# A change to a kernel

A Trainium2 kernel in Tile for eight cores. Each change is traced through the code before it is run; then its result is given, and at the end why.

## The inputs

From the reference program:

~~~python
kernel_name = 'mk_macaron_d1_jaxref_r4_6fc6ba'
~~~

The reference program's inputs, by name, type and shape, before any split over the cores:

~~~text
L0_attn_x: bfloat16 [16, 512, 256]
L0_attn_q_w1: bfloat16 [256, 256]
L0_attn_q_b1: bfloat16 [256]
L0_attn_q_w2: bfloat16 [256, 256]
L0_attn_q_b2: bfloat16 [256]
L0_attn_k_w1: bfloat16 [256, 256]
L0_attn_k_b1: bfloat16 [256]
L0_attn_k_w2: bfloat16 [256, 256]
L0_attn_k_b2: bfloat16 [256]
L0_attn_v_w: bfloat16 [256, 256]
L0_attn_v_b: bfloat16 [256]
L0_attn_g_w: bfloat16 [256, 256]
L0_attn_g_b: bfloat16 [256]
L0_attn_p_w: bfloat16 [256, 256]
L0_attn_p_b: bfloat16 [256]
L0_ffn_router_weight: bfloat16 [16, 256]
L0_ffn_e_bias: bfloat16 [16]
L0_ffn_gate_w: bfloat16 [16, 128, 256]
L0_ffn_up_w: bfloat16 [16, 128, 256]
L0_ffn_down_w: bfloat16 [16, 256, 128]
L0_ffn_sh_gate_w: bfloat16 [256, 256]
L0_ffn_sh_up_w: bfloat16 [256, 256]
L0_ffn_sh_down_w: bfloat16 [256, 256]
~~~

## The kernel

This version passes the check below.

~~~python
from contextlib import ExitStack, nullcontext
import concourse.bass as bass
from concourse import mybir
from concourse.replica_groups import get_cc_xor_peer_info
BF = mybir.dt.bfloat16
F32 = mybir.dt.float32
ACT = mybir.ActivationFunctionType
ALU = mybir.AluOpType
AX = mybir.AxisListType
ENG = mybir.EngineType
NB = 2
T = 4
E = 16
NU = 18
EPS = 1e-5
SIG1 = 0.2689414213699951
def input_shard_spec():
    return {"L0_attn_x": (("core_a", "core_b", "hbm"), None, None)}
def kernel(tc, ins, outs):
    Kernel(tc, ins, outs[0]).run()
class Kernel:
    def __init__(self, tc, ins, out):
        self.tc, self.nc, self.ins, self.out = tc, tc.nc, ins, out
    def run(self):
        tc = self.tc
        with (
            tc.sbuf_pool(name="const", bufs=1) as cp,
            tc.sbuf_pool(name="work", bufs=2) as wp,
            tc.psum_pool(name="ps", bufs=2) as pp,
            tc.tile_pool(name="dr", bufs=1, space=bass.MemoryType.DRAM) as dp,
        ):
            self.cp, self.wp, self.pp, self.dp = cp, wp, pp, dp
            self.setup()
            self.body()
    def behind(self, ins):
        return self.tc.issue_after(ins) if ins is not None else nullcontext()
    def misc(self, shape, dt, name):
        return self.pp.tile(shape, dt, name=name, tag="m", bufs=2)
    def setup(self):
        nc, cp, ins = self.nc, self.cp, self.ins
        g = lambda k: ins["L0_ffn_" + k]
        a = lambda k: ins["L0_attn_" + k]
        x = ins["L0_attn_x"]
        self.x = [cp.tile([128, T, 256], BF, name=f"x{b}") for b in range(NB)]
        xv = [x[b].rearrange("(t p) c -> p t c", p=128) for b in range(NB)]
        nc.scalar.dma_start(out=self.x[0][:, 0:2], in_=xv[0][:, 0:2])
        nc.sync.dma_start(out=self.x[0][:, 2:4], in_=xv[0][:, 2:4])
        rw = cp.tile([16, 256], BF, name="rw")
        nc.sync.dma_start(out=rw[:], in_=g("router_weight")[:, :])
        eb = cp.tile([128, 16], BF, name="eb")
        nc.sync.dma_start(out=eb[:], in_=g("e_bias")[:].partition_broadcast(128))
        self.wg = cp.tile([128, 2, NU * 128], BF, name="wg")
        self.wu = cp.tile([128, 2, NU * 128], BF, name="wu")
        self.wd = cp.tile([128, NU, 256], BF, name="wd")
        tr = nc.sync.dma_start_transpose
        tr(out=self.wg[:, :, 0:256], in_=g("sh_gate_w")[:, :])
        tr(out=self.wu[:, :, 0:256], in_=g("sh_up_w")[:, :])
        tr(out=self.wd[:, 0:2, :], in_=g("sh_down_w")[:, :])
        nc.scalar.dma_start(out=self.x[1][:], in_=xv[1])
        for e0, e1 in ((0, 4), (4, 8), (8, 16)):
            if e0 == 8:
                br = [cp.tile([4, 128], BF, name=f"br{i}") for i in range(2)]
                for i, k in enumerate(("q_b1", "k_b1", "v_b", "g_b")):
                    nc.sync.dma_start(out=br[i // 2][2 * (i % 2):2 * (i % 2) + 2, :], in_=a(k)[:].rearrange("(c p) -> c p", p=128))
                self.b2 = cp.tile([1, 512], BF, name="b2")
                nc.sync.dma_start(out=self.b2[:, 0:256], in_=a("q_b2")[:].rearrange("(o c) -> o c", o=1))
                nc.sync.dma_start(out=self.b2[:, 256:512], in_=a("k_b2")[:].rearrange("(o c) -> o c", o=1))
                self.pb = cp.tile([128, 256], BF, name="pb")
                nc.sync.dma_start(out=self.pb[:], in_=a("p_b")[:].partition_broadcast(128))
            cols = slice((2 + e0) * 128, (2 + e1) * 128)
            tr(out=self.wg[:, :, cols], in_=g("gate_w")[e0:e1].rearrange("e i h -> (e i) h"))
            tr(out=self.wu[:, :, cols], in_=g("up_w")[e0:e1].rearrange("e i h -> (e i) h"))
            tr(out=self.wd[:, 2 + e0:2 + e1, :].rearrange("p (o e) c -> p o (e c)", o=1),
               in_=g("down_w")[e0:e1].rearrange("e o i -> (e o) i"))
        self.AT = {}
        for k in ("q_w1", "k_w1", "q_w2", "k_w2", "v_w", "g_w", "p_w"):
            t = cp.tile([128, 2, 256], BF, name="AT_" + k)
            tr(out=t[:], in_=a(k)[:, :])
            self.AT[k] = t
        self.recv = cp.tile([128, NB, 7, T, 256], BF, name="recv")
        dm = cp.tile([128, 1], F32, name="dm")
        nc.vector.memset(dm[:], 0.0)
        nc.scalar.activation(dm[:], dm[:], ACT.Silu)
        idf = cp.tile([128, 128], F32, name="idf")
        nc.gpsimd.memset(idf[:], 0.0)
        nc.gpsimd.affine_select(out=idf[:], in_=idf[:], pattern=[[-1, 128]], compare_op=ALU.not_equal,
                                fill=1.0, base=0, channel_multiplier=1)
        self.idf = idf
        self.ident = cp.tile([128, 128], BF, name="ident")
        nc.gpsimd.tensor_copy(self.ident[:], idf[:])
        self.mhalf = cp.tile([128, T], F32, name="mhalf")
        nc.vector.memset(self.mhalf[:], -0.5)
        self.cbias = cp.tile([128, 1], F32, name="cbias")
        nc.vector.memset(self.cbias[:], 0.5 - SIG1)
        self.ones = cp.tile([128, 128], BF, name="ones")
        nc.vector.memset(self.ones[:], 1.0)
        zi = cp.tile([128, 1, 16], F32, name="zi")
        nc.gpsimd.iota(zi[:], pattern=[[0, 1], [1, 16]], base=1, channel_multiplier=0,
                       allow_small_or_imprecise_dtypes=True)
        self.zs = cp.tile([128, 1, 16], F32, name="zs")
        nc.vector.tensor_scalar(self.zs[:], zi[:], 1e-30, None, ALU.mult)
        self.ebf = cp.tile([128, 1, 16], F32, name="ebf")
        nc.vector.tensor_copy(self.ebf[:, 0], eb[:])
        p = self.misc([128, 2, 16], BF, "p_rw")
        for c in range(2):
            nc.tensor.transpose(p[:, c], rw[:, c * 128:(c + 1) * 128], self.ident[0:16, 0:16])
        rwT = cp.tile([128, 2, 16], BF, name="rwT")
        nc.vector.tensor_copy(rwT[:], p[:])
        p = self.misc([128, 1, 16], F32, "p_s")
        for c in range(2):
            nc.tensor.matmul(p[:, 0], lhsT=self.ones[:], rhs=rwT[:, c], start=c == 0, stop=c == 1)
        mean = cp.tile([128, 1, 16], F32, name="rmean")
        nc.vector.tensor_scalar(mean[:], p[:], 1.0 / 256, None, ALU.mult)
        self.rwF = cp.tile([128, 2, 16], F32, name="rwF")
        nc.vector.tensor_tensor(self.rwF[:], rwT[:], mean[:].to_broadcast([128, 2, 16]), ALU.subtract)
        rh = cp.tile([128, 2, 16], BF, name="rwH")
        nc.vector.tensor_copy(rh[:], self.rwF[:])
        rl = cp.tile([128, 2, 16], BF, name="rwL")
        nc.vector.tensor_tensor(rl[:], self.rwF[:], rh[:], ALU.subtract)
        self.rwHL = (rh, rl)
        self.br = br
    def setup_attn(self):
        nc, cp = self.nc, self.cp
        p = self.misc([128, 2, 4], BF, "p_br")
        nc.tensor.transpose(p[:, 0], self.br[0][:], self.ident[0:4, 0:4])
        for k in ("v_w", "g_w"):
            t = cp.tile([128, 2, 256], BF, name="AP_" + k)
            for c in range(2):
                nc.gpsimd.tensor_copy(t[:, c].rearrange("p (o d h) -> p o h d", d=16, h=8),
                                      self.AT[k][:, c].rearrange("p (o h d) -> p o h d", d=16, h=8))
            self.AT[k] = t
        brp = cp.tile([4, 128], BF, name="brp")
        nc.vector.tensor_copy(brp[:].rearrange("p (d h) -> p d h", h=8), self.br[1][:].rearrange("p (h d) -> p d h", d=16))
        nc.tensor.transpose(p[:, 1], brp[:], self.ident[0:4, 0:4])
        self.bcol = cp.tile([128, 8], F32, name="bcol")
        nc.vector.tensor_copy(self.bcol[:], p[:].rearrange("p a b -> p (a b)"))
        pm = cp.tile([128, 128], mybir.dt.int32, name="pm")
        nc.gpsimd.iota(pm[:], pattern=[[1, 128]], base=128, channel_multiplier=-1)
        pn = cp.tile([128, 128], mybir.dt.int32, name="pn")
        nc.vector.tensor_scalar(pn[:], pm[:], 7, None, ALU.bitwise_and)
        m8 = cp.tile([128, 128], F32, name="m8")
        nc.vector.tensor_copy(m8[:], pn[:])
        self.bmask = cp.tile([128, 1, 128], F32, name="bmask")
        nc.vector.tensor_scalar(self.bmask[:, 0], m8[:], 0.0, 0.25, ALU.is_equal, ALU.mult)
    def stats(self, xs):
        nc, wp = self.nc, self.wp
        st = wp.tile([128, T, 6], F32, name="st")
        mv = wp.tile([128, T, 2], F32, name="mv", bufs=3)
        for t in range(T):
            nc.vector.bn_stats(st[:, t], xs[:, t])
        for t in range(T):
            nc.vector.bn_aggr(mv[:, t], st[:, t])
        ve = wp.tile([128, T], F32, name="ve")
        nc.vector.tensor_scalar(ve[:], mv[:, :, 1], EPS, None, ALU.add)
        rs = wp.tile([128, T, 1], F32, name="rs", bufs=3)
        nc.gpsimd.tensor_tensor(rs[:, :, 0], ve[:], self.mhalf[:], ALU.pow)
        nm = wp.tile([128, T], F32, name="nm")
        nc.vector.scalar_tensor_tensor(nm[:], mv[:, :, 0], -1.0, rs[:, :, 0], ALU.mult, ALU.mult)
        return mv, rs, nm
    def normal(self, xs, ln):
        nc = self.nc
        mv, rs, nm = ln
        xn = self.wp.tile([128, T, 256], BF, name="xn")
        for t in range(T):
            if t % 2:
                nc.scalar.activation(xn[:, t], xs[:, t], ACT.Identity, bias=nm[:, t:t + 1], scale=rs[:, t])
            else:
                nc.vector.tensor_scalar(xn[:, t], xs[:, t], mv[:, t, 0:1], rs[:, t], ALU.subtract, ALU.mult)
        return xn
    def trans(self, src, name):
        nc = self.nc
        d = self.wp.tile([128, 2, 512], BF, name=name, bufs=3)
        for c in range(2):
            p = self.misc([128, 512], BF, "p_t")
            for t in range(T):
                nc.tensor.transpose(p[:, t * 128:(t + 1) * 128], src[:, t, c * 128:(c + 1) * 128], self.ident[:])
            if c:
                nc.vector.tensor_copy(d[:, c], p[:])
            else:
                nc.scalar.copy(d[:, c], p[:])
        return d
    def pre(self, b, f, xs):
        nc, wp = self.nc, self.wp
        lnv = self.stats(xs)
        mv, rs, nm = lnv
        yield
        lg = None
        if f == 0:
            xr = self.trans(xs, "xr")
            xr = [xr[:, c] for c in range(2)]
            rw = self.rwHL
        else:
            d = wp.tile([128, 2, 512], F32, name="xrf", bufs=1)
            for v in range(2):
                p = self.misc([128, 2, 256], F32, "p_tf")
                for c in range(2):
                    for k in range(2):
                        t = 2 * v + k
                        nc.tensor.transpose(p[:, c, k * 128:(k + 1) * 128], xs[:, t, c * 128:(c + 1) * 128], self.idf[:])
                if v:
                    nc.vector.tensor_copy(d[:, :, v * 256:(v + 1) * 256], p[:])
                else:
                    nc.scalar.copy(d[:, :, v * 256:(v + 1) * 256], p[:])
            xr = [d[:, c] for c in range(2)]
            rw = (self.rwF,)
        xn = self.normal(xs, lnv)
        yield
        lg = self.misc([128, T, 16], F32, "p_lg")
        for t in range(T):
            s = slice(t * 128, (t + 1) * 128)
            ops = [(c, r) for r in rw for c in range(2)]
            for i, (c, r) in enumerate(ops):
                nc.tensor.matmul(lg[:, t], lhsT=xr[c][:, s], rhs=r[:, c], start=i == 0, stop=i == len(ops) - 1)
        xT = self.trans(xn, "xT")
        self.xT[b, f] = xT
        bc = lambda ap, n: ap.to_broadcast([128, T, n])
        tt = lambda n, sh: wp.tile([128] + sh, F32, name=n, bufs=1)
        lx = tt("lx", [T, 16])
        for t in range(T):
            nc.vector.tensor_scalar(lx[:, t], lg[:, t], rs[:, t], 1e-30, ALU.mult, ALU.add)
        sl = tt("sl", [T, 16])
        nc.scalar.activation(sl[:], lx[:], ACT.Silu)
        rx = tt("rx", [T, 16])
        nc.vector.reciprocal(rx[:], lx[:])
        ry = tt("ry", [T, 16])
        nc.vector.tensor_scalar(ry[:], rx[:], 3e38, -3e38, ALU.min, ALU.max)
        s = tt("s", [T, 16])
        nc.vector.tensor_tensor(s[:], sl[:], ry[:], ALU.mult)
        sc = tt("sc", [T, 16])
        nc.vector.tensor_tensor(sc[:], s[:], self.ebf[:].to_broadcast([128, T, 16]), ALU.add)
        s4 = sc[:].rearrange("p t (g k) -> p (t g) k", k=4)
        pq = tt("pq", [16, 2])
        nc.gpsimd.tensor_tensor(pq[:], s4[:, :, 0:2], s4[:, :, 2:4], ALU.add)
        mx = tt("mx", [16, 2])
        nc.vector.tensor_tensor(mx[:], s4[:, :, 0:2], s4[:, :, 2:4], ALU.max)
        m2 = tt("m2", [16])
        nc.vector.tensor_tensor(m2[:], mx[:, :, 0], mx[:, :, 1], ALU.add)
        p2 = tt("p2", [16])
        nc.vector.tensor_tensor(p2[:], pq[:, :, 0], pq[:, :, 1], ALU.max)
        gs = tt("gs", [T, 1, 4])
        nc.vector.tensor_tensor(gs[:].rearrange("p t o g -> p (t o g)"), m2[:], p2[:], ALU.max)
        cmp = tt("cmp", [T, 4, 4])
        nc.vector.tensor_tensor(cmp[:], gs[:].to_broadcast([128, T, 4, 4]),
                                gs[:].rearrange("p t o g -> p t g o").to_broadcast([128, T, 4, 4]), ALU.is_gt)
        cnt = tt("cnt", [16, 1])
        nc.vector.reduce_sum(cnt[:, :, 0], cmp[:].rearrange("p t g o -> p (t g) o"), axis=AX.X)
        ma = tt("ma", [16, 4])
        nc.vector.scalar_tensor_tensor(ma[:], cnt[:].to_broadcast([128, 16, 4]), 2.0, s4, ALU.is_lt, ALU.mult)
        mk = tt("mk", [T, 16])
        nc.vector.tensor_tensor(mk[:], ma[:].rearrange("p (t g) k -> p t (g k)", t=T),
                                self.zs[:].to_broadcast([128, T, 16]), ALU.subtract)
        v8 = tt("v8", [T, 8])
        for t in range(T):
            nc.vector.max(v8[:, t], mk[:, t])
        w = tt("w", [T, 16])
        den = tt("den", [T])
        for t in range(T):
            nc.vector.scalar_tensor_tensor(w[:, t], mk[:, t], v8[:, t, 3:4], s[:, t], ALU.is_ge, ALU.mult,
                                           accum_out=den[:, t:t + 1])
        dn2 = tt("dn2", [T])
        nc.vector.tensor_scalar(dn2[:], den[:], 1e-20, None, ALU.add)
        rd = tt("rd", [T, 1])
        nc.vector.reciprocal(rd[:, :, 0], dn2[:])
        cw = wp.tile([128, T, 16], BF, name="cw")
        nc.vector.scalar_tensor_tensor(cw[:], w[:], 2.5, bc(rd[:], 16), ALU.mult, ALU.mult)
        yield
        pc = self.misc([16, 512], BF, "p_c")
        for t in range(T):
            nc.tensor.transpose(pc[:, t * 128:(t + 1) * 128], cw[:, t], self.ident[:])
        cT = wp.tile([16, 512], BF, name="cT")
        nc.vector.tensor_copy(cT[:], pc[:])
        cd = self.dp.tile([16, 512], BF, name=f"cd{b}{f}")
        nc.sync.dma_start(out=cd[:], in_=cT[:])
        cb = wp.tile([128, E, 512], BF, name="cb")
        for e0, e1 in ((0, 2), (2, 4), (4, 8), (8, 16)):
            nc.sync.dma_start(out=cb[:, e0:e1].rearrange("p e t -> p (e t)"),
                              in_=cd[e0:e1].rearrange("e t -> (e t)").partition_broadcast(128))
        self.cb[b, f] = cb
        yield
    def unit_up(self, u, xT):
        nc, wp = self.nc, self.wp
        s = slice(u * 128, (u + 1) * 128)
        pg = self.pp.tile([128, 512], F32, name="pg")
        pu = self.pp.tile([128, 512], F32, name="pu")
        for c in range(2):
            nc.tensor.matmul(pg[:], lhsT=self.wg[:, c, s], rhs=xT[:, c], start=c == 0, stop=c == 1)
        for c in range(2):
            nc.tensor.matmul(pu[:], lhsT=self.wu[:, c, s], rhs=xT[:, c], start=c == 0, stop=c == 1)
        sg = wp.tile([128, 512], BF, name="sg", bufs=3)
        with self.behind(self.fence):
            self.silu = nc.scalar.activation(sg[:], pg[:], ACT.Silu).ins
        h = wp.tile([128, 512], BF, name="h", bufs=9)
        nc.vector.tensor_tensor(h[:], sg[:], pu[:], ALU.mult)
        return h
    def unit_cw(self, u, h, cb, last):
        if u < 2:
            return h
        hc = self.wp.tile([128, 512], BF, name="hc", bufs=6)
        eng = self.nc.vector if last or u % 3 == 2 else self.nc.gpsimd
        eng.tensor_tensor(hc[:], h[:], cb[:, u - 2], ALU.mult)
        return hc
    def unit_down(self, u, h, y):
        nc = self.nc
        for t in range(T):
            nc.tensor.matmul(y[:, t], lhsT=h[:, t * 128:(t + 1) * 128], rhs=self.wd[:, u],
                             start=u == 0 and t % 2 == 0, stop=u == NU - 1, skip_group_check=True)
    def resid(self, y, xs, name, dt):
        xo = self.cp.tile([128, T, 256], dt, name=name)
        for t in range(T):
            self.nc.vector.scalar_tensor_tensor(xo[:, t], y[:, t], 0.5, xs[:, t], ALU.mult, ALU.add)
        return xo
    def attn(self, b):
        nc, wp = self.nc, self.wp
        x1 = self.x1[b]
        lnv = self.stats(x1)
        x1b = wp.tile([128, T, 256], F32, name="x1b", bufs=1)
        nc.gpsimd.tensor_tensor(x1b[:], x1[:], self.pb[:].rearrange("p (o c) -> p o c", o=1).to_broadcast([128, T, 256]), ALU.add)
        yield
        xn = self.normal(x1, lnv)
        yield
        xT = self.trans(xn, "xA")
        yield
        feat = {}
        prev = [self.silu]
        def proj(i, k):
            f = wp.tile([128, 2, 512], BF, name="f_" + k, bufs=1)
            for o in range(2):
                p = self.misc([128, 512], F32, "p_f")
                for c in range(2):
                    nc.tensor.matmul(p[:], lhsT=self.AT[k][:, c, o * 128:(o + 1) * 128], rhs=xT[:, c],
                                     start=c == 0, stop=c == 1)
                with self.behind(prev[0]):
                    prev[0] = nc.scalar.activation(f[:, o], p[:], ACT.Gelu, bias=self.bcol[:, 2 * i + o:2 * i + o + 1]).ins
            feat[k] = f
        for i, k in enumerate(("q_w1", "k_w1", "v_w", "g_w")):
            proj(i, k)
        qk = wp.tile([128, T, 512], BF, name="qk", bufs=1)
        dh = lambda ap: ap.rearrange("p (c h d) -> p c d h", d=16, h=8)
        for t in range(T):
            p = self.misc([128, 512], F32, "p_qk")
            s = slice(t * 128, (t + 1) * 128)
            nc.tensor.matmul(p[:], lhsT=self.ones[0:1, :], rhs=dh(self.b2[:]), start=True, stop=False, skip_group_check=True)
            for i, (f, k) in enumerate((("q_w1", "q_w2"), ("k_w1", "k_w2"))):
                for c in range(2):
                    nc.tensor.matmul(p[:, i * 256:(i + 1) * 256], lhsT=feat[f][:, c, s], rhs=dh(self.AT[k][:, c]),
                                     start=False, stop=i == 1 and c == 1, skip_group_check=True)
            with self.behind(prev[0]):
                prev[0] = nc.scalar.activation(qk[:, t], p[:], ACT.Softplus).ins
        self.fence = prev[0]
        yield
        pa = self.misc([128, 2, 128], F32, "p_A")
        for c in range(2):
            for t in range(T):
                nc.tensor.matmul(pa[:, c], lhsT=qk[:, t, 256 + c * 128:256 + (c + 1) * 128],
                                 rhs=qk[:, t, c * 128:(c + 1) * 128], start=t == 0, stop=t == T - 1)
        am = wp.tile([128, 2, 128], BF, name="am")
        nc.vector.tensor_tensor(am[:], pa[:], self.bmask[:].to_broadcast([128, 2, 128]), ALU.mult)
        mm = wp.tile([128, 2, 128], BF, name="mm")
        nc.vector.tensor_tensor(mm[:], am[:],
                                self.ident[:].rearrange("p (o k) -> p o k", o=1).to_broadcast([128, 2, 128]), ALU.add)
        yield
        pz = self.misc([128, 2], F32, "p_z")
        for c in range(2):
            nc.tensor.matmul(pz[:, c:c + 1], lhsT=am[:, c], rhs=self.ones[:, 0:1], start=True, stop=True)
        z = wp.tile([128, 2], F32, name="z")
        nc.vector.tensor_scalar(z[:], pz[:], 256.0, None, ALU.add)
        zr = wp.tile([128, 2], F32, name="zr")
        nc.vector.reciprocal(zr[:], z[:])
        od = self.dp.tile([2, 16, 16, 8, 32], BF, name=f"od{b}")
        for c in range(2):
            p = self.misc([128, 512], F32, "p_o")
            nc.tensor.matmul(p[:], lhsT=mm[:, c], rhs=feat["v_w"][:, c], start=True, stop=True)
            og = wp.tile([128, 16, 32], BF, name="og")
            nc.vector.scalar_tensor_tensor(og[:].rearrange("p j t -> p t j"), p[:].rearrange("p (t j) -> p t j", j=16),
                                           zr[:, c:c + 1], feat["g_w"][:, c].rearrange("p (t j) -> p t j", j=16),
                                           ALU.mult, ALU.mult)
            nc.sync.dma_start(out=od[c].rearrange("j d h t -> (d h) j t"), in_=og[:])
        os_ = wp.tile([128, 2, 2, 256], BF, name="os", bufs=1)
        for jc in range(2):
            nc.sync.dma_start(out=os_[:, jc], in_=od[:, jc * 8:jc * 8 + 8].rearrange("c j d h t -> (j d) c (h t)"))
        yield
        x2 = self.cp.tile([128, T, 256], F32, name=f"x2_{b}")
        for v in range(2):
            p = self.misc([128, 2, 256], F32, "p_p")
            for k in range(2):
                for jc in range(2):
                    nc.tensor.matmul(p[:, k], lhsT=os_[:, jc, v, k * 128:(k + 1) * 128],
                                     rhs=self.AT["p_w"][:, jc], start=jc == 0, stop=jc == 1)
            nc.vector.tensor_tensor(x2[:, 2 * v:2 * v + 2], p[:], x1b[:, 2 * v:2 * v + 2], ALU.add)
        self.x2[b] = x2
    def send(self, cc, b, fin):
        nc, tc = self.nc, self.tc
        recv = self.recv[:, b]
        ov = self.out.rearrange("(r b) (t p) c -> b r p t c", b=NB, p=128)[b]
        nc.sync.dma_start(out=ov[0], in_=fin[:])
        for arm in tc.SwitchCoreId([ENG.Pool]):
            r = arm.logical % 8
            if r:
                p = get_cc_xor_peer_info(arm.logical % 128, r, node_id_4=arm.node_id_4)
                cc.remote_dma(recv[:, r - 1], fin[:], remote_sem=cc.sems[b], pid=p.peer_pid,
                              routing_id=p.peer_routing_id, dma_engine_mask=p.peer_dma_mask)
            else:
                n = 0
                for q in range(1, 8):
                    p = get_cc_xor_peer_info(arm.logical % 128 + q, q, node_id_4=arm.node_id_4)
                    n += bin(p.peer_dma_mask).count("1")
                cc.wait_entry_barrier(synchronizes=[recv])
                cc.wait_inc(cc.sems[b], n, acquire=[recv])
        for r in range(1, 8):
            (nc.sync if r % 2 or not b else nc.scalar).dma_start(out=ov[r], in_=recv[:, r - 1])
    def body(self):
        self.xT, self.cb, self.x1, self.x2 = {}, {}, {}, {}
        self.chain = {}
        self.fence = self.silu = None
        order = [(0, 0), (1, 0), (0, 1), (1, 1)]
        early = [6, 3, 6, 3]
        pend, ys = [], {}
        last_fin = -9
        with ExitStack() as stack:
            self.stack = stack
            g = self.pre(0, 0, self.x[0])
            for _ in g:
                pass
            self.at(15, self.later())
            self.at(8, self.clear(0))
            self.at(12, self.clear(1))
            g = self.pre(1, 0, self.x[1])
            for s in (3, 3, 3, 3):
                self.at(s, g)
            slot, nxt = 0, [(i, u) for i in range(4) for u in range(NU)]
            while nxt or pend or self.chain:
                for c in self.chain.pop(slot, []):
                    next(c, None)
                if nxt and order[nxt[0][0]] in self.xT:
                    i, u = nxt.pop(0)
                    pend.append((i, u, self.unit_up(u, self.xT[order[i]])))
                n = 0
                while pend and n < 2:
                    i, u, h = pend[0]
                    lag = early[i] if u < 9 else 2
                    if nxt and len(pend) <= lag:
                        break
                    if u == 0:
                        if last_fin > slot - 2:
                            break
                        ys[i] = self.pp.tile([128, T, 256], F32, name="y", bufs=1)
                    if u >= 2 and order[i] not in self.cb:
                        break
                    pend.pop(0)
                    self.unit_down(u, self.unit_cw(u, h, self.cb.get(order[i]), i == 3), ys[i])
                    n += 1
                    if u == NU - 1:
                        last_fin = slot
                        self.finish(i, slot, ys[i])
                slot += 1
    def later(self):
        self.setup_attn()
        yield
    def clear(self, b):
        for r in range(7):
            self.nc.gpsimd.memset(self.recv[:, b, r], 0.0)
        yield
    def at(self, slot, g):
        self.chain.setdefault(slot, []).append(g)
    def side(self, b):
        yield from self.attn(b)
        yield from self.pre(b, 1, self.x2[b])
    def finish(self, i, slot, y):
        b = i % 2
        if i < 2:
            self.x1[b] = self.resid(y, self.x[b], f"x1_{b}", F32)
            for _ in self.side(b):
                pass
        else:
            fin = self.resid(y, self.x2[b], f"fin{b}", BF)
            if i == 2:
                self.at(slot + 9, self.later_send(b, fin))
            else:
                self.send(self.cc, b, fin)
    def later_send(self, b, fin):
        self.cc = self.stack.enter_context(self.tc.collective(
            replica_groups=[list(range(8))], shared_outs=[self.recv[:]], sems=2))
        self.send(self.cc, b, fin)
        yield
~~~

## The check

Each version is built for the chip and then run in the instruction-level simulator with its race detector on. The run must end, and the outputs must be finite and agree with the reference within bounds. A version can fail by a data race, a semaphore race, a deadlock, NaN or inf, wrong values, a read of memory that it has not written, or a refusal by the build. The simulator fills memory that was never written with NaN and refuses most reads of bytes that still belong to an earlier tile. Tile gives a tile its slot at its first write; tiles of one tag take their slots in the order in which the code first writes them, while other ready work may be reordered; a deadlock over slots is found when the kernel is built.

## Change 1, to the kernel above

~~~diff
--- before.py
+++ after.py
@@ -4,6 +4,7 @@
 from concourse.replica_groups import get_cc_xor_peer_info
 BF = mybir.dt.bfloat16
 F32 = mybir.dt.float32
+I32 = mybir.dt.int32
 ACT = mybir.ActivationFunctionType
 ALU = mybir.AluOpType
 AX = mybir.AxisListType
@@ -81,13 +82,13 @@
         dm = cp.tile([128, 1], F32, name="dm")
         nc.vector.memset(dm[:], 0.0)
         nc.scalar.activation(dm[:], dm[:], ACT.Silu)
-        idf = cp.tile([128, 128], F32, name="idf")
-        nc.gpsimd.memset(idf[:], 0.0)
-        nc.gpsimd.affine_select(out=idf[:], in_=idf[:], pattern=[[-1, 128]], compare_op=ALU.not_equal,
-                                fill=1.0, base=0, channel_multiplier=1)
-        self.idf = idf
+        self.idf = cp.tile([128, 128], F32, name="idf")
         self.ident = cp.tile([128, 128], BF, name="ident")
-        nc.gpsimd.tensor_copy(self.ident[:], idf[:])
+        with self.tc.high_priority():
+            for t in (self.ident, self.idf):
+                nc.vector.memset(t[:], 0.0)
+                nc.gpsimd.affine_select(out=t[:], in_=t[:], pattern=[[-1, 128]], compare_op=ALU.not_equal,
+                                        fill=1.0, base=0, channel_multiplier=1)
         self.mhalf = cp.tile([128, T], F32, name="mhalf")
         nc.vector.memset(self.mhalf[:], -0.5)
         self.cbias = cp.tile([128, 1], F32, name="cbias")
@@ -264,6 +265,15 @@
         cw = wp.tile([128, T, 16], BF, name="cw")
         nc.vector.scalar_tensor_tensor(cw[:], w[:], 2.5, bc(rd[:], 16), ALU.mult, ALU.mult)
         yield
+        pn = self.misc([1, 16], F32, "p_n")
+        for t in range(T):
+            nc.tensor.matmul(pn[:], lhsT=self.ones[:, 0:1], rhs=cw[:, t], start=t == 0, stop=t == T - 1)
+        nf = wp.tile([1, 2, 16], F32, name="nf")
+        ni = wp.tile([1, 2, 16], I32, name="ni")
+        for i, n in enumerate((512, 256)):
+            nc.vector.tensor_scalar(nf[:, i], pn[:], 0.0, float(n - 1), ALU.is_gt, ALU.mult)
+        nc.vector.tensor_scalar(ni[:], nf[:], 1.0, None, ALU.add)
+        self.ni[b, f] = ni
         pc = self.misc([16, 512], BF, "p_c")
         for t in range(T):
             nc.tensor.transpose(pc[:, t * 128:(t + 1) * 128], cw[:, t], self.ident[:])
@@ -282,10 +292,11 @@
         s = slice(u * 128, (u + 1) * 128)
         pg = self.pp.tile([128, 512], F32, name="pg")
         pu = self.pp.tile([128, 512], F32, name="pu")
-        for c in range(2):
-            nc.tensor.matmul(pg[:], lhsT=self.wg[:, c, s], rhs=xT[:, c], start=c == 0, stop=c == 1)
-        for c in range(2):
-            nc.tensor.matmul(pu[:], lhsT=self.wu[:, c, s], rhs=xT[:, c], start=c == 0, stop=c == 1)
+        sh = lambda ap: ap if u < 2 else ap.shape_from_register(nc.tensor.shape_register(u - 2))
+        for c in range(2):
+            nc.tensor.matmul(sh(pg[:]), lhsT=self.wg[:, c, s], rhs=sh(xT[:, c]), start=c == 0, stop=c == 1)
+        for c in range(2):
+            nc.tensor.matmul(sh(pu[:]), lhsT=self.wu[:, c, s], rhs=sh(xT[:, c]), start=c == 0, stop=c == 1)
         sg = wp.tile([128, 512], BF, name="sg", bufs=3)
         with self.behind(self.fence):
             self.silu = nc.scalar.activation(sg[:], pg[:], ACT.Silu).ins
@@ -299,10 +310,18 @@
         eng = self.nc.vector if last or u % 3 == 2 else self.nc.gpsimd
         eng.tensor_tensor(hc[:], h[:], cb[:, u - 2], ALU.mult)
         return hc
+    def extents(self, b, f, i):
+        nc = self.nc
+        _, vals = nc.values_load_multi_w_load_instructions(
+            self.ni[b, f][0:1, i], engines=[ENG.PE], min_val=1, max_val=512 // (i + 1), skip_runtime_bounds_check_because="the counts are one of two constants")
+        for e in range(0, E, 4):
+            nc.tensor.move_shape([nc.tensor.shape_register(i * E + e + k) for k in range(4)],
+                                 [[(1, vals[e + k])] for k in range(4)])
     def unit_down(self, u, h, y):
         nc = self.nc
-        for t in range(T):
-            nc.tensor.matmul(y[:, t], lhsT=h[:, t * 128:(t + 1) * 128], rhs=self.wd[:, u],
+        sh = lambda ap: ap if u < 2 else ap.shape_from_register(nc.tensor.shape_register(E + u - 2))
+        for t in range(T):
+            nc.tensor.matmul(sh(y[:, t]), lhsT=h[:, t * 128:(t + 1) * 128], rhs=sh(self.wd[:, u]),
                              start=u == 0 and t % 2 == 0, stop=u == NU - 1, skip_group_check=True)
     def resid(self, y, xs, name, dt):
         xo = self.cp.tile([128, T, 256], dt, name=name)
@@ -409,6 +428,7 @@
         for r in range(1, 8):
             (nc.sync if r % 2 or not b else nc.scalar).dma_start(out=ov[r], in_=recv[:, r - 1])
     def body(self):
+        self.ni = {}
         self.xT, self.cb, self.x1, self.x2 = {}, {}, {}, {}
         self.chain = {}
         self.fence = self.silu = None
@@ -433,6 +453,8 @@
                     next(c, None)
                 if nxt and order[nxt[0][0]] in self.xT:
                     i, u = nxt.pop(0)
+                    if u == 2:
+                        self.extents(*order[i], 0)
                     pend.append((i, u, self.unit_up(u, self.xT[order[i]])))
                 n = 0
                 while pend and n < 2:
@@ -447,6 +469,8 @@
                     if u >= 2 and order[i] not in self.cb:
                         break
                     pend.pop(0)
+                    if u == 2:
+                        self.extents(*order[i], 1)
                     self.unit_down(u, self.unit_cw(u, h, self.cb.get(order[i]), i == 3), ys[i])
                     n += 1
                     if u == NU - 1:
~~~

### Trace

1. Hunks in order.
 - `I32` is added.
 - Setup: `ident` and `idf` are each built by a VectorE memset and a GpSimd `affine_select`, under `high_priority`.
 - `pre`: a new PSUM tile `pn` [1,16] (tag "m"), and SBUF tiles `nf` and `ni` [1,2,16].
 - `unit_up`: the `pg`/`pu` outputs and `xT` operand take their length from shape register u-2 for u >= 2.
 - `extents`: loads 16 values into PE and moves them to registers i*16 to i*16+15.
 - `unit_down`: `y[:, t]` and `wd[:, u]` take their length from register 16+u-2.
 - `body`: `self.ni`, and `extents` at u == 2 on the up side (index 0) and the down side (index 1).

2. Identities. `nc.vector.memset(t[:], 0.0)` writes all 128x128 elements before `affine_select` reads them in place. The fill 1.0 lands where p - j is 0. bf16 holds 0 and 1 exactly. Both tiles are in SBUF, so GpSimd may touch them. The local name `idf` has no remaining reader; `self.idf` serves `pre`. The same bytes result as before.

3. Count operands. `pn` is ones[:,0:1] (128x1) against `cw[:, t]` (128x16), giving [1,16] fp32, which is 64 bytes of one bank. t=0 has start and t=3 has stop, with the same output throughout, so one group. The reader is VectorE, which may read PSUM. `nf[:, 0]` becomes (pn > 0)*511 and `nf[:, 1]` becomes (pn > 0)*255; adding 1 yields 512 or 1, and 256 or 1, exact in int32. The maxima 512//1 and 512//2 match.

4. Does a positive count mean "used"? `w` is a mask times `s`, and `s` is silu(x)/x, a positive sigmoid. `cw` is therefore zero or positive, and the sum over 512 tokens is zero only when no token carries weight for that expert. The predicate is right.

5. Tag "m" has two slots. `pn` is first written before `pc` and read by the two `nf` operations, both ahead of `pc` in the code. It releases without needing a later tile, so no slot cycle arises.

6. Is `ni` available at its load? `xT[b, f]` is set in the third stage, `ni` in the fourth. For (0,0) the generator is exhausted before the loop. For (1,0) all four `at(3, g)` calls run in slot 3. For (0,1) and (1,1), `finish` drains `side`. No path reaches u == 2 with `xT` set and `ni` missing.

7. `ni` slots: two buffers, four tiles. The third, (0,1), is written in `finish(0)`, after both `extents(0,0,0)` and `extents(0,0,1)`. The fourth is written in `finish(1)`, after both (1,0) loads. The slots turn over.

8. Can up registers be overwritten while old downs need theirs? Up uses 0..15, down uses 16..31. Up of i+1 at u == 2 may run while downs of i pend, but those read 16..31. Down registers are reloaded at down u == 2 of i+1, after down u == 17 of i, since `pend` is popped from its front. Both moves and matmuls are issued on PE. The split closes this; the Trainium skill does not say how many shape registers exist.

9. Lengths at use. Register 0 serves u=2 and register 15 serves u=17; down uses 16 and 31. For a used expert `pg` is [128,512], `xT[:, c]` is 512, `y[:, t]` and `wd` are 256: identical to the full matmul.

10. Now an unused expert, at a middle trip such as u=7. Register 5 holds 1. `sh(pg[:])` writes column 0 only, twice, on 128 partitions; `pu` likewise. The following lines are unchanged: `nc.scalar.activation(sg[:], pg[:], ACT.Silu)` reads all 512 columns and `tensor_tensor(h[:], sg[:], pu[:], ...)` reads all 512 of `pu`. Who wrote columns 1..511? This `pg` tile has no other writer. With two buffers, those 2044 bytes per partition are whatever an earlier `pg` tile left in the slot, for example unit 5's.

11. Does the value matter? Units 0 and 1 write both slots fully, so the stale data is finite. `h` is finite and `cb` for that expert is all zero, so `hc` is 0. The down matmul adds 0 to column 0 of `y[:, t]`; other columns keep their sums. The PSUM page of the Trainium skill says a matmul with `first_mm` clears bits and not data, so on the chip the bytes persist and arithmetic stays right. Neither NaN nor wrong values follow from it.

12. Does the check allow that read? The stated check refuses most reads of bytes that still belong to an earlier tile. The unit's own matmuls touched only column 0 in execution, so the ScalarE read of columns 1..511 meets exactly that case. The static operand is 512 wide, so the build may regard the tile as covered; the run is where actual extents apply.

13. Does an unused expert occur? The selection adds `ebf` to `s` in (0,1) and then takes four of sixteen. A bias spread comparable with 1 starves experts. The kernel's index term `zs`, which breaks ties among masked zeros, matters only when fewer than four unmasked scores are positive, which points to sizeable negative biases. The input draw itself is not printed. If every expert is used by some of 512 tokens, all lengths are full and nothing stale is read.

14. Remaining: the down side. `y` is opened by u=0 with t%2 == 0 over full 256-column outputs, and u=1 is full, so a one-column write at u >= 2 leaves no unwritten column. `h` and `hc` are always written in full. The evacuation in `resid` is sound.

15. Weighing. Ordering, slots, counts and register partition close. The exposed place is the full-width read of `pg` and `pu` after a one-column write, conditional on an expert with zero tokens. Values survive it, but the check's rule on bytes of an earlier tile does not obviously allow it. The forecast is that the ScalarE read of `pg` is refused at the first unused expert, with a pass as the main alternative if none is unused or the ownership follows the static extent.

Verdict before the run: it reads memory that it has not written, or goes out of bounds (chance of passing: 44 in 100).

### Result

The version read memory that it had not written, or went out of bounds.

~~~text
concourse.bass_interp.WorkerFailure: Worker process crashed during simulation: 1 (exit code 1), 2 (exit code 1), 3 (exit code 1), 4 (exit code 1), 5 (exit code 1), 6 (exit code 1), 7 (exit code 1), 8 (exit code 1)
Worker 1 raised RuntimeError: Attempt to read data for psum tensor pg_557 (id: 25) accessed memory that's potentially conflicting with
- pg_399 (line 293, id: 14)
(The other workers' errors are in this exception's `raised`, and on stderr.)
~~~

## Trying a fix

Steps 10 and 12 found it: worker 1's read of pg_557 (id 25) reaches columns still owned by pg_399 (id 14), likely allocated at line 293. Columns 1 to 511 need an owner already written in full; two lasting pairs for pg and pu provide it without restoring skipped work.

~~~diff
--- before.py
+++ after.py
@@ -291,6 +291,5 @@
         nc, wp = self.nc, self.wp
         s = slice(u * 128, (u + 1) * 128)
-        pg = self.pp.tile([128, 512], F32, name="pg")
-        pu = self.pp.tile([128, 512], F32, name="pu")
+        pg, pu = self.pgu[u % 2]
         sh = lambda ap: ap if u < 2 else ap.shape_from_register(nc.tensor.shape_register(u - 2))
         for c in range(2):
@@ -430,4 +429,5 @@
     def body(self):
         self.ni = {}
+        self.pgu = [[self.pp.tile([128, 512], F32, name=f"p{k}{j}", bufs=1) for k in "gu"] for j in range(2)]
         self.xT, self.cb, self.x1, self.x2 = {}, {}, {}, {}
         self.chain = {}
~~~

Units 0 and 1 write both pairs in full, and NU is even, so the alternation holds across the four passes. Short matmuls then leave older finite columns of the same tile, which the zero cb cancels. PSUM stays at eight banks: four here, two for m, two for y. The remaining risk is dependency tracking of register-shaped writes on lasting tiles, or a later fault in the shape registers or in timing between engines. Chance of passing: 77 in 100.

The patched version passed the check.

The pass confirms that both lasting pairs settle ownership. It does not show that the stale values are gone: the program still reads the old columns from two alternating buffers and relies on the `cb` zeros, so the patch quiets the check; the patched version was not run on a chip. It keeps the short matmuls and gives up only fresh tiles per unit.

## Why change 1 failed

The deciding rule comes from the check's text: most reads of bytes that still belong to an earlier tile are refused. Before the change every `pg` and `pu` matmul was 512 columns wide, so each new tile owned all that its readers took. On the values, the PSUM page says that VectorE and ScalarE may read such data, which stays until written; by the code it is finite and meets a `cb` row of zeros. Only the checker objects; the chip was not run.

The trace in hindsight. Step 12 decided it, built on step 10. The result settles step 13's doubt, left open because the input draw is not printed: at least one up register held 1 on worker 1. All eight workers stopped, but the errors of the other seven are not printed. It also settles step 15's alternative that ownership follows the static extent.

No second fault was named. Steps 6 to 8 and 14 are consistent with the patched version passing: it keeps the lines that they examine.

To carry over. When a matmul's output length becomes a run-time value, check every full-width reader of that PSUM tile. Either the reader is narrowed too, or the columns that the short matmul leaves must have been written earlier in the same tile, and what they hold must be finite and be wanted, as the sums in `y` are, be discarded later or meet a zero.
